# A change to a kernel

A Trainium2 kernel in raw Bass. Each change is traced through the code before it is run; then its result is given, and at the end why.

## The inputs

From the reference program:

~~~python
kernel_name = 'mk_prb_d1_jaxref_r4_5c1961'
~~~

The reference program's inputs, by name, type and shape:

~~~text
L0_attn_hidden_states: float32 [4, 1024, 256]
L0_attn_attn_norm_w: float32 [256]
L0_attn_Wq: float32 [256, 128]
L0_attn_Wk: float32 [256, 128]
L0_attn_Wv: float32 [256, 256]
L0_attn_Wg: float32 [256, 256]
L0_attn_Wgk1: float32 [256, 16]
L0_attn_Wgk2: float32 [16, 128]
L0_attn_bgk2: float32 [128]
L0_attn_gnorm_w: float32 [64]
L0_attn_Wo: float32 [256, 256]
L0_attn_mlp_norm_w: float32 [256]
L0_attn_W_gate: float32 [256, 704]
L0_attn_W_up: float32 [256, 704]
L0_attn_W_down: float32 [704, 256]
L0_ffn_norm_scale: float32 [256]
L0_ffn_w_router: float32 [8, 256]
L0_ffn_w_up: float32 [8, 1408, 256]
L0_ffn_w_down: float32 [8, 256, 704]
~~~

## The kernel

This version passes the check below. Parts that the changes do not touch are left out, as marked.

~~~python
from contextlib import ExitStack
import concourse.bass as bass
from concourse import mybir
ALU = mybir.AluOpType
ACT = mybir.ActivationFunctionType
AX = mybir.AxisListType.X
RMAX = bass.bass_isa.ReduceOp.max
F32 = mybir.dt.float32
F32R = mybir.dt.float32r
F16 = mybir.dt.float16
I32 = mybir.dt.int32
P = 128
U = 4
XS = 1024.0
WS = 8192.0
TINY = 1e-12
class Tile:
    def __init__(self, h, q):
        self.h, self.q = h, q
        self.i = h * U + q
    def back(self, k):
        d = (self.q - k) // U
        return Tile(self.h + d if d else self.h, (self.q - k) % U)
def wait(eng, sem, value):
    if isinstance(value, int) and value <= 0:
        return
    eng.wait_ge(sem, value)
def rep(ap, axis, n):
    a = ap.unsqueeze(axis)
    shape = list(a.shape)
    shape[axis] = n
    return a.to_broadcast(shape)
def program(nc, x, wqk, wvg, wgk1t, wgk2, bgk2, gnw, anw, mnw, fnw, wr, wo, wup, wdn, out):
    NTOK, D = x.shape
    NT = NTOK // P
    KD = D // P
    E = wr.shape[2]
    NH, TOPK, CH = 4, 2, 64
    DK, DV = wqk.shape[2] // 2, wvg.shape[2] // 2
    dk, dv = DK // NH, DV // NH
    QSCALE = float(dk) ** -0.5
    GSCALE = 1.0 / 16.0
    BT = 1024 // P
    R = E + 1
    NUP = wup.shape[3]
    HID = NUP // 2
    KH = (HID + P - 1) // P
    HT = HID - (KH - 1) * P
    MT = (NTOK * TOPK + E * (P - 1)) // P
    TT = NT + MT
    NSLOT = MT * P
    SL = [(0, 256), (256, 256), (512, HID - 512)]
    UPH, UPL, DNH, DNL = 0, KD * NUP, 2 * KD * NUP, 2 * KD * NUP + KH * D
    RW = DNL + KH * D
    ROW2 = NTOK + P
    assert KD == 2 and KH == 6 and NT == U * E and P == NH * dk and P == 2 * CH
    rows = nc.dram_tensor("rows", (ROW2 + NTOK, D), F32, kind="Internal").ap()
    meta = nc.dram_tensor("meta", (NSLOT, 2), I32, kind="Internal").ap()
    with ExitStack() as ctx:
        def sb(name, shape, dt=F32):
            return ctx.enter_context(nc.sbuf_tensor(name, shape, dt))
        made = {}
        def sem(name):
            if name not in made:
                made[name] = ctx.enter_context(nc.semaphore(name))
            return made[name]
        bank = [ctx.enter_context(nc.psum_tensor(f"bank{n}", [P, 512], F32)) for n in range(8)]
        ident = sb("ident", [P, P])
        ones = sb("ones", [P, P])
        tri = sb("tri", [P, P])
        fnw_sb = sb("fnw_sb", [P, KD])
# ... lines 72 to 75 left out
        ids = sb("ids", [P, TT, 2], I32)
        tab = sb("tab", [P, TT, 3])
# ... lines 78 to 81 left out
        meta_sb = sb("meta_sb", [P, MT, 2], I32)
        oneh = sb("oneh", [P, MT, E])
        iota_r = sb("iota_r", [P, E])
        ids2 = sb("ids2", [P, TT], I32)
# ... lines 86 to 90 left out
        idslot = sb("idslot", [P, U, 2], I32)
        tabslot = sb("tabslot", [P, U, 3])
        ysc = sb("ysc", [P, MT])
        xT_h = sb("xT_h", [P, 2, KD, P], F16)
        xT_l = sb("xT_l", [P, 2, KD, P], F16)
        sg = sb("sg", [P, HID])
        hid = sb("hid", [P, HID])
        hT_h = sb("hT_h", [P, KH, P], F16)
        hT_l = sb("hT_l", [P, KH, P], F16)
        yo = sb("yo", [P, U, D])
        pm = sb("pm", [P, KD])
        pmn = sb("pmn", [P, KD])
        pr = sb("pr", [P, 2])
        am = sb("am", [P, 2])
        amg = sb("amg", [P, 2])
        ia = sb("ia", [P, 2])
        am2 = sb("am2", [P, 1])
        fu = sb("fu", [P, KD])
        fd = sb("fd", [P, 1])
        wall0 = (nc.sbuf_base + 31) // 32 * 32
        wall = nc.alloc_sbuf_tensor_at("wall", [P, R, RW], F16, offset=wall0)
        assert wall0 + R * RW * 2 <= nc.sbuf_usable_end
        place = [wall0 + RW * 2]
        def over(name, shape, dt=F32):
            n = 4
            for s in shape[1:]:
                n *= s
            t = nc.alloc_sbuf_tensor_at(name, shape, dt, offset=place[0])
            place[0] += (n + 31) // 32 * 32
            assert place[0] <= wall0 + R * RW * 2
            return t
        CQ, CK, CV, CR, CO = DK, 2 * DK, 3 * DK, 3 * DK + 2 * DV, 3 * DK + 2 * DV + E
# ... lines 123 to 205 left out
        iota_e = over("iota_e", [P, E])
        iota_e8 = over("iota_e8", [P, E])
        iota_j = over("iota_j", [P, MT])
        cmp = over("cmp", [P, MT, E])
        rj = over("rj", [P, MT])
        NCST = 14 + 4 + NH + 8
        def part(r, first, n, p=P):
            return wall[0:p, bass.ds(r, 1), first:first + n].rearrange("p o n -> p (o n)")
        def up_ap(e, lo, k):
            return part(e, (UPH, UPL)[lo] + k * NUP, NUP)
        def dn_ap(e, lo):
            return part(e, (DNH, DNL)[lo], KH * D)
        def run2(eng, step):
            for q in range(U):
                step(0, q, q, 1)
            with eng.Fori(1, E - 1) as h:
                for q in range(U):
                    step(h, q, U + q, h + 1)
            for q in range(U):
                step(E - 1, q, (E - 1) * U + q, E, False)
            for q in range(U):
                step(E, q, NT + q)
            last = (TT - 1) // U
            with eng.Fori(E + 1, last) as h:
                for q in range(U):
                    step(h, q, (E + 1) * U + q)
            for i in range(last * U, TT + 4):
                step(i // U, i % U, i)
        block = ctx.enter_context(nc.Block())
        wsem = sem("weights_loaded")
        def phase1_done(eng):
            eng.wait_ge(sem("wo_done"), NT)
            eng.wait_ge(sem("n_ready"), NT)
            eng.wait_ge(sem("og1_ready"), NT)
            eng.wait_ge(sem("base_ready"), NT)
            for s in range(2):
                eng.wait_ge(sem(f"row_out{s}"), 16 * NT // 2)
                eng.wait_ge(sem(f"n_out{s}"), 16 * NT // 2)
                eng.wait_ge(sem(f"base_out{s}"), 16 * NT // 2)
        @block.sync
        def _(sp):
            for dst, src in (
                (w1r[:, :, CQ:CV], wqk.rearrange("k p n -> p k n")),
                (w1r[:, :, CV:CR], wvg.rearrange("k p n -> p k n")),
                (w1r[:, :, CR:CO], wr.rearrange("k p n -> p k n")),
                (w1r[:, :, CO:NC1], wo.rearrange("k p n -> p k n")),
                (gk1_sb[:], wgk1t), (gk2_sb[:], wgk2), (bgk[:], bgk2),
                (anw_sb[:], anw), (fnw_sb[:], fnw), (mnw_sb[:], mnw),
                (gnw_sb[0:dv, :], gnw), (gnw_sb[dv:2 * dv, :], gnw),
            ):
                sp.dma_start(dst, src).then_inc(wsem, 16)
            sp.dma_start(stage_u[:], wup[0].rearrange("k p n -> p k n")).then_inc(sem("stage_u_in"), 16)
            sp.dma_start(stage_d[:, 0:KH - 1, :], wdn[0, 0:(KH - 1) * P, :].rearrange("(c p) n -> p c n", p=P)).then_inc(sem("stage_d_in"), 16)
            sp.dma_start(stage_d[0:HT, KH - 1, :], wdn[0, (KH - 1) * P:HID, :]).then_inc(sem("stage_d_in"), 16)
            sp.wait_ge(sem("fill_ready"), 1)
            sp.dma_start(rows[NTOK:NTOK + P, :], zrow[:]).then_inc(sem("fill_out"), 16)
            def load(t):
                wait(sp, sem("xs_ready"), t.i - U + 1)
                wait(sp, sem("xr_ready"), t.i - U + 1)
                sp.dma_start(xin[:, t.q, :], x[bass.ds(t.i * P, P), :]).then_inc(sem(f"x_in{t.q}"), 16)
            def body(h, q, i):
                l = Tile(h, q)
                if i + 2 < NT:
                    load(l.back(-2))
                d = l.back(4)
                if 0 <= i - 4 < NT:
                    sp.wait_ge(sem("n_ready"), d.i + 1)
                    sp.dma_start(rows[bass.ds(d.i * P + ROW2, P), :], n_sb[:, d.q % 2, :]).then_inc(sem(f"n_out{d.q % 2}"), 16)
                    sp.wait_ge(sem("base_ready"), d.i + 1)
                    sp.dma_start(out[bass.ds(d.i * P, P), :], b_sb[:, d.q % 2, :]).then_inc(sem(f"base_out{d.q % 2}"), 16)
                if i < NT:
                    sp.wait_ge(sem("xr_ready"), l.i + 1)
                    sp.dma_start(rows[bass.ds(l.i * P, P), :], xr[:, q % 2, :]).then_inc(sem(f"row_out{q % 2}"), 16)
            def weights(e):
                sp.wait_ge(sem("up_lo"), 2 * e)
                sp.dma_start(stage_u[:], wup[bass.ds(e, 1), :, :, :].rearrange("o k p n -> p (o k) n")).then_inc(sem("stage_u_in"), 16)
                sp.wait_ge(sem("dn_lo"), e)
                sp.dma_start(stage_d[:, 0:KH - 1, :], wdn[bass.ds(e, 1), 0:(KH - 1) * P, :].rearrange("o (c p) n -> p (o c) n", p=P)).then_inc(sem("stage_d_in"), 16)
                sp.dma_start(stage_d[0:HT, KH - 1, :], wdn[bass.ds(e, 1), (KH - 1) * P:HID, :].rearrange("o p n -> (o p) n")).then_inc(sem("stage_d_in"), 16)
            load(Tile(0, 0))
            load(Tile(0, 1))
            for i in range(2 * U):
                body(i // U, i % U, i)
            with sp.Fori(2, NT // U - 1) as h:
                for q in range(U):
                    body(h, q, 2 * U + q)
            weights(1)
            for i in range(NT - U, NT + 4):
                body(i // U, i % U, i)
            with sp.Fori(2, R) as e:
                weights(e)
            for q in range(U):
                sp.wait_ge(sem(f"meta_out{q}"), 16 * NT * TOPK // U)
            sp.dma_start(meta_sb[:], meta.rearrange("(j p) c -> p j c", p=P)).then_inc(sem("meta_in"), 16)
        @block.gpsimd
        def _(pool):
            g = nc.gpsimd
            g.memset(ident[:], 0.0).then_inc(sem("cst"), 1)
            g.memset(ones[:], 1.0).then_inc(sem("cst"), 1)
            g.memset(smask[:], 1.0).then_inc(sem("cst"), 1)
            g.memset(hmask[:], 0.0).then_inc(sem("cst"), 1)
# ... lines 307 to 312 left out
            g.memset(zrow[:], 0.0).then_inc(sem("fill_ready"), 1)
            g.iota(padm[:, :, 0], pattern=[[0, MT]], base=NTOK, channel_multiplier=1).then_inc(sem("padm"), 1)
            g.memset(padm[:, :, 1], 0).then_inc(sem("padm"), 1)
            pool.wait_ge(sem("padm"), 2)
            pool.wait_ge(sem("fill_ready"), 1)
            pool.wait_ge(sem("cst"), 10)
            g.dma_start(meta.rearrange("(j p) c -> p j c", p=P), padm[:]).then_inc(sem("added"), 16)
            g.memset(stage_d[HT:P, KH - 1, :], 0.0).then_inc(sem("cst"), 1)
            pool.wait_ge(sem("cst"), 11)
            g.affine_select(out=ident[:], in_=ident[:], compare_op=ALU.not_equal, fill=1.0, base=0,
# ... lines 323 to 340 left out
            g.iota(iota_j[:], pattern=[[P, MT]], base=0, channel_multiplier=0, allow_small_or_imprecise_dtypes=True).then_inc(sem("cst"), 1)
            g.iota(ids[:, 0:NT, 0], pattern=[[P, NT]], base=ROW2, channel_multiplier=1).then_inc(sem("cst"), 1)
            g.iota(ids[:, 0:NT, 1], pattern=[[P, NT]], base=0, channel_multiplier=1).then_inc(sem("cst"), 1)
            g.memset(etab[:, 0:NT], 0).then_inc(sem("cst"), 1)
            g.iota(pairs[:, :, :, 0], pattern=[[P, NT], [0, TOPK]], base=0, channel_multiplier=1).then_inc(sem("cst"), 1)
            def allreduce(col):
                g.partition_all_reduce(am[:, col:col + 1], pr[:, col:col + 1], P, RMAX).then_inc(sem("am_up" if col == 0 else "am_dn"), 1)
            def body(h, q, i):
                l = Tile(h, q)
# ... lines 350 to 378 left out
            for i in range(2 * U):
                body(i // U, i % U, i)
                if i == 1:
                    pool.wait_ge(sem("pr_up"), 1)
                    allreduce(0)
                    pool.wait_ge(sem("pr_dn"), 1)
                    allreduce(1)
            with pool.Fori(2, NT // U) as h:
                for q in range(U):
                    body(h, q, 2 * U + q)
            for i in range(NT, NT + 4):
                body(i // U, i % U, i)
            phase1_done(pool)
            pool.wait_ge(sem("fill_out"), 16)
            pool.wait_ge(sem("added"), 16)
            pool.wait_ge(sem("slots_ready"), 2)
            def step(h, q, i, e=None, more=True):
                t = Tile(h, q)
                w = t.back(4)
                if i == NT:
                    pool.wait_ge(sem("tab_full"), 4)
                add = i >= 4 and i - 4 < TT
                if add:
                    pool.wait_ge(sem("y_ready"), w.i + 1)
                    wait(pool, sem("added"), w.i * 16 + 16)
                    g.tensor_copy(idslot[:, q, 1:2], ids2[:, bass.ds(w.i, 1)]).then_inc(sem("sid_ready"), 1)
                if i < TT:
                    wait(pool, sem("xt_done"), t.i - 3)
                    g.tensor_copy(idslot[:, q, 0:1], ids[:, bass.ds(t.i, 1), 0]).then_inc(sem("id_ready"), 1)
                if i < NT:
                    wait(pool, sem(f"meta_out{q}"), h * 16 * TOPK)
                    for k in range(TOPK):
                        g.tensor_copy(ptok[:, q, k, :], pairs[:, bass.ds(t.i, 1), k, :].rearrange("p o c -> p (o c)")).then_inc(sem("pt_ready"), 1)
                        g.tensor_copy(pslot[:, q, k:k + 1], slot_i[:, bass.ds(t.i, 1), k]).then_inc(sem("pt_ready"), 1)
                    pool.wait_ge(sem("pt_ready"), (t.i + 1) * 2 * TOPK)
                if add:
                    pool.wait_ge(sem("sid_ready"), w.i + 1)
                if e is not None and q < 2:
                    pool.wait_ge(sem("pr_up" if q == 0 else "pr_dn"), e + 1)
                if i < TT:
                    pool.wait_ge(sem("id_ready"), t.i + 1)
                    g.tensor_copy(tabslot[:, q, :], tab[:, bass.ds(t.i, 1), :].rearrange("p o c -> p (o c)")).then_inc(sem("tab_ready"), 1)
                    g.indirect_dma_start(out=xg[:, q, :], out_offset=None, in_=rows,
                                         in_offset=bass.IndirectOffsetOnAxis(ap=idslot[:, q, 0:1], axis=0)).then_inc(sem(f"x_gat{q}"), 16)
                if add:
                    g.indirect_dma_start(out=out, out_offset=bass.IndirectOffsetOnAxis(ap=idslot[:, q, 1:2], axis=0),
                                         in_=yo[:, q, :], in_offset=None, bounds_check=NTOK - 1, oob_is_err=False,
                                         compute_op=ALU.add).then_inc(sem("added"), 16)
                if i < NT:
                    for k in range(TOPK):
                        g.indirect_dma_start(out=meta, out_offset=bass.IndirectOffsetOnAxis(ap=pslot[:, q, k:k + 1], axis=0),
                                             in_=ptok[:, q, k, :], in_offset=None).then_inc(sem(f"meta_out{q}"), 16)
                if e is not None and q < 2:
                    allreduce(q)
            run2(pool, step)
            pool.wait_ge(sem("added"), 16 * TT + 16)
        @block.scalar
        def _(act):
            s = nc.scalar
            act.preload_act_table_set("natural_log_exp_and_others")
            for k in range(KD):
                act.wait_ge(sem("w1_scaled"), k + 1)
                s.activation(w1h[:, k, :], w1r[:, k, :], ACT.Copy).then_inc(sem("w1_hi"), 1)
            def hi_up(e, k):
                act.wait_ge(sem("fu_ready"), e + 1)
                s.activation(up_ap(e, 0, k), stage_u[:, k, :], ACT.Copy, scale=fu[:, k:k + 1]).then_inc(sem("up_hi"), 1)
            def hi_dn(e):
                act.wait_ge(sem("fd_ready"), e + 1)
                s.activation(dn_ap(e, 0), stage_d[:].rearrange("p c n -> p (c n)"), ACT.Copy, scale=fd[:]).then_inc(sem("dn_hi"), 1)
            def body(h, q, i):
                l = Tile(h, q)
                a, b, c, d = l.back(1), l.back(2), l.back(3), l.back(4)
                A, B, C = 0 <= i - 1 < NT, 0 <= i - 2 < NT, 0 <= i - 3 < NT
# ... lines 452 to 456 left out
                if B:
                    act.wait_ge(sem("kt_done"), b.i + 1)
                    wait(act, sem("m_done"), b.i - 1)
                    s.activation(ken[0:CH, bp, 0, :], bank[4][0:CH, P:2 * P], ACT.Copy).then_inc(sem("ken_ready"), 1)
                    s.activation(ken[CH:P, bp, 1, :], bank[4][CH:P, P:2 * P], ACT.Copy).then_inc(sem("ken_ready"), 1)
                if 0 <= i - 4 < NT:
                    act.wait_ge(sem("r2_ready"), d.i + 1)
                    wait(act, sem(f"n_out{1 - dp}"), 8 * (d.i - 1 - (1 - dp)) + 16)
                    s.activation(n_sb[:, dp, :], x2[:, dp, :], ACT.Copy, scale=r2[:, dp:dp + 1]).then_inc(sem("n_ready"), 1)
                if A:
                    act.wait_ge(sem("qk_done"), a.i + 1)
                    s.activation(au[:], bank[1][:, 0:P], ACT.Abs, bias=bgk[:]).then_inc(sem("au_ready"), 1)
                    act.wait_ge(sem("au_ready"), a.i + 1)
                    s.activation(e1[:], au[:], ACT.Exp, scale=-1.0).then_inc(sem("e1_ready"), 1)
                    act.wait_ge(sem("e1_ready"), a.i + 1)
                    wait(act, sem("gl_ready"), a.i)
                    s.activation(le[:], e1[:], ACT.Ln, bias=ones[:, 0:1]).then_inc(sem("le_ready"), 1)
                if i < NT:
                    act.wait_ge(sem("t1_done"), l.i + 1)
                    wait(act, sem("vg_done"), l.i - 1)
                    s.activation(xh[:, lp].rearrange("p k n -> p (k n)"), bank[0][:, 0:D], ACT.Copy).then_inc(sem("xh_ready"), 1)
                if C:
                    act.wait_ge(sem("t2_done"), c.i + 1)
                    wait(act, sem("wo_done"), c.i)
                    s.activation(oh_[:].rearrange("p k n -> p (k n)"), bank[6][:, 0:D], ACT.Copy).then_inc(sem("oh_ready"), 1)
                if A:
                    act.wait_ge(sem("bs_ready"), a.i + 1)
                    wait(act, sem("st_steps"), 5 * (a.i - 1))
                    s.activation(eb[:, ap, :], bs[:], ACT.Exp, scale=GSCALE).then_inc(sem("eb_ready"), 1)
                    wait(act, sem("ke_ready"), a.i)
                    s.activation(enb[:], bs[:], ACT.Exp, scale=-GSCALE).then_inc(sem("enb_ready"), 1)
                    act.wait_ge(sem("vg_done"), a.i + 1)
                    wait(act, sem("m_done"), a.i - 1)
                    wait(act, sem("o_done"), a.i - 1)
                    s.activation(v_sb[:, ap, :], bank[2][:, 0:DV], ACT.Copy).then_inc(sem("v_ready"), 1)
                    wait(act, sem("lg_ready"), a.i)
                    s.activation(eg[:], bank[2][:, DV:2 * DV], ACT.Exp, scale=-1.0).then_inc(sem("eg_ready"), 1)
                    act.wait_ge(sem("eg_ready"), a.i + 1)
                    wait(act, sem("sig_ready"), a.i)
                    s.activation(gs1[:], eg[:], ACT.Ln, bias=ones[:, 0:1]).then_inc(sem("lg_ready"), 1)
                if C:
                    act.wait_ge(sem("x2_ready"), c.i + 1)
                    s.activation(sq2[:], x2[:, cp, :], ACT.Square, accum_out=s2[:, cp:cp + 1]).then_inc(sem("s2_ready"), 1)
                if A:
                    act.wait_ge(sem("lg_ready"), a.i + 1)
                    wait(act, sem("gs_ready"), a.i)
                    s.activation(sig[:], gs1[:], ACT.Exp, scale=-1.0).then_inc(sem("sig_ready"), 1)
            for i in range(2 * U):
                body(i // U, i % U, i)
# ... lines 506 to 510 left out
            with act.Fori(2, NT // U) as h:
                for q in range(U):
                    body(h, q, 2 * U + q)
            for i in range(NT, NT + 4):
                body(i // U, i % U, i)
            act.wait_ge(sem("rt_ex"), 1)
            s.activation(ex[:].rearrange("p t e -> p (t e)"), sc2[:].rearrange("p t e -> p (t e)"), ACT.Exp).then_inc(sem("ex_ready"), 1)
            act.wait_ge(sem("rt_em2"), 1)
            s.activation(em2[:], m2[:], ACT.Exp).then_inc(sem("ex_ready"), 1)
            phase1_done(act)
            def step(h, q, i, e=None, more=True):
                t = Tile(h, q)
                u, d = t.back(1), t.back(2)
                if 0 <= i - 2 < TT:
                    act.wait_ge(sem("ht_done"), d.i + 1)
                    wait(act, sem("dn_done"), d.i)
                    s.activation(hT_h[:, 0:4, :].rearrange("p c n -> p (c n)"), bank[5][:], ACT.Copy).then_inc(sem("hth_ready"), 1)
                    s.activation(hT_h[:, 4, :], bank[6][:, 0:P], ACT.Copy).then_inc(sem("hth_ready"), 1)
                    s.activation(hT_h[0:HT, 5, :], bank[6][0:HT, P:2 * P], ACT.Copy).then_inc(sem("hth_ready"), 1)
                if i < TT:
                    act.wait_ge(sem("xt_done"), t.i + 1)
                    wait(act, sem("up_done"), 3 * (t.i - 1))
                    s.activation(xT_h[:, q % 2].rearrange("p k n -> p (k n)"), bank[0][:, 0:D], ACT.Copy, scale=XS).then_inc(sem("xth_ready"), 1)
                if 0 <= i - 1 < TT:
                    act.wait_ge(sem("tab_ready"), u.i + 1)
                    for n, (o, w) in enumerate(SL):
                        act.wait_ge(sem("up_done"), 3 * u.i + n + 1)
                        wait(act, sem("h_ready"), 3 * (u.i - 1) + n + 1)
                        s.activation(sg[:, o:o + w], bank[1 + n][:, 0:w], ACT.Silu, scale=tabslot[:, u.q, 0:1]).then_inc(sem("sg_ready"), 1)
                if e is not None:
                    if q < 2:
                        hi_up(e, q)
                    if q == 2:
                        hi_dn(e)
            run2(act, step)
        @block.vector
        def _(dve):
            v = nc.vector
            dve.wait_ge(wsem, 16 * 12)
            dve.wait_ge(sem("gk_done"), 2)
            for k in range(KD):
                v.tensor_scalar(w1r[:, k, 0:DK], bank[0][:, k * DK:(k + 1) * DK], anw_sb[:, k:k + 1], None, ALU.mult).then_inc(sem("w1_steps"), 1)
                v.tensor_scalar(w1r[:, k, CQ:CR], w1r[:, k, CQ:CR], anw_sb[:, k:k + 1], None, ALU.mult).then_inc(sem("w1_steps"), 1)
                v.tensor_scalar(w1r[:, k, CR:CO], w1r[:, k, CR:CO], fnw_sb[:, k:k + 1], None, ALU.mult).then_inc(sem("w1_steps"), 1)
                v.tensor_scalar(w1r[:, k, CO:NC1], w1r[:, k, CO:NC1], gnw_sb[:], None, ALU.mult).then_inc(sem("w1_scaled"), 1)
            for n, w in enumerate((mnw_sb, fnw_sb)):
                v.tensor_scalar(nneg[:, n, :], w[:], -1.0, None, ALU.mult).then_inc(sem("nabs_ready"), 1)
                dve.wait_ge(sem("nabs_ready"), 2 * n + 1)
                v.tensor_tensor(nabs[:, n, :], nneg[:, n, :], w[:], ALU.max).then_inc(sem("nabs_ready"), 1)
            dve.wait_ge(sem("w1_steps"), 3 * KD)
            for k in range(KD):
                dve.wait_ge(sem("w1_hi"), k + 1)
                v.tensor_tensor(w1l[:, k, :], w1r[:, k, :], w1h[:, k, :].bitcast(F32), ALU.subtract).then_inc(sem("w1_lo"), 1)
            dve.wait_ge(sem("cst"), NCST)
            def amax_up(e, n):
                dve.wait_ge(sem("stage_u_in"), (e + 1) * 16)
                v.tensor_reduce(pm[:], stage_u[:], AX, ALU.max, apply_absolute_value=True).then_inc(sem("pm_steps"), 1)
                dve.wait_ge(sem("pm_steps"), 2 * e + 1)
                v.tensor_tensor(pmn[:], pm[:], nabs[:, n, :], ALU.mult).then_inc(sem("pm_steps"), 1)
                dve.wait_ge(sem("pm_steps"), 2 * e + 2)
                v.tensor_reduce(pr[:, 0:1], pmn[:], AX, ALU.max).then_inc(sem("pr_up"), 1)
            def amax_dn(e):
                dve.wait_ge(sem("stage_d_in"), (e + 1) * 32)
                v.tensor_reduce(pr[:, 1:2], stage_d[:].rearrange("p c n -> p (c n)"), AX, ALU.max, apply_absolute_value=True).then_inc(sem("pr_dn"), 1)
            def scale_up(e, nw):
                n = sem("su_steps")
                dve.wait_ge(sem("am_up"), e + 1)
                v.tensor_scalar(amg[:, 0:1], am[:, 0:1], TINY, None, ALU.max).then_inc(n, 1)
                dve.wait_ge(n, 3 * e + 1)
                v.reciprocal(ia[:, 0:1], amg[:, 0:1]).then_inc(n, 1)
                v.tensor_scalar(ext[:, 0, bass.ds(e, 1)], amg[:, 0:1], 1.0 / (WS * XS), None, ALU.mult).then_inc(n, 1)
                dve.wait_ge(n, 3 * e + 3)
                v.tensor_scalar(fu[:], nw[:], ia[:, 0:1], WS, ALU.mult, ALU.mult).then_inc(sem("fu_ready"), 1)
                v.tensor_scalar(ext[:, 1, bass.ds(e, 1)], ia[:, 0:1], 0.5 / (WS * XS), None, ALU.mult).then_inc(sem("kap_ready"), 1)
            def scale_dn(e):
                n = sem("sd_steps")
                dve.wait_ge(sem("am_dn"), e + 1)
                v.tensor_scalar(amg[:, 1:2], am[:, 1:2], TINY, None, ALU.max).then_inc(n, 1)
                dve.wait_ge(n, 4 * e + 1)
                v.reciprocal(ia[:, 1:2], amg[:, 1:2]).then_inc(n, 1)
                v.tensor_tensor(am2[:], amg[:, 0:1], amg[:, 0:1], ALU.mult).then_inc(n, 1)
                dve.wait_ge(n, 4 * e + 3)
                v.tensor_scalar(fd[:], ia[:, 1:2], WS, None, ALU.mult).then_inc(sem("fd_ready"), 1)
                v.tensor_scalar(ext[:, 2, bass.ds(e, 1)], am2[:], amg[:, 1:2], 2.0 / WS, ALU.mult, ALU.mult).then_inc(n, 1)
            def lo_up(e, k):
                dve.wait_ge(sem("up_hi"), 2 * e + k + 1)
                v.scalar_tensor_tensor(up_ap(e, 1, k), stage_u[:, k, :], fu[:, k:k + 1], up_ap(e, 0, k), ALU.mult, ALU.subtract).then_inc(sem("up_lo"), 1)
            def lo_dn(e):
                dve.wait_ge(sem("dn_hi"), e + 1)
                v.scalar_tensor_tensor(dn_ap(e, 1), stage_d[:].rearrange("p c n -> p (c n)"), fd[:], dn_ap(e, 0), ALU.mult, ALU.subtract).then_inc(sem("dn_lo"), 1)
            def body(h, q, i):
                l = Tile(h, q)
                a, b, c = l.back(1), l.back(2), l.back(3)
                A, B, C = 0 <= i - 1 < NT, 0 <= i - 2 < NT, 0 <= i - 3 < NT
# ... lines 605 to 619 left out
                if i < NT:
                    dve.wait_ge(n, 2 * l.i + 2)
                    wait(dve, sem("sd_ready"), l.i)
                    v.tensor_scalar(ve[:, 0:1], mv[:, lp, 1:2], 1e-5, None, ALU.add).then_inc(sem("ve_ready"), 1)
                    v.tensor_scalar(ve[:, 1:2], mv[:, lp, 1:2], 1.0 + 1e-6, 1e-11, ALU.mult, ALU.add).then_inc(sem("ve_ready"), 1)
                if B:
# ... lines 626 to 678 left out
                if A:
                    dve.wait_ge(sem("eb_ready"), a.i + 1)
                    wait(dve, sem("qbd_ready"), a.i - 1)
                    wait(dve, sem("o_done"), a.i - 1)
                    v.scalar_tensor_tensor(qe[:, ap, :], bank[1][:, P:2 * P], QSCALE, eb[:, ap, :], ALU.mult, ALU.mult).then_inc(sem("qe_ready"), 1)
                    dve.wait_ge(sem("enb_ready"), a.i + 1)
                    wait(dve, sem("kt_done"), a.i - 1)
                    v.tensor_tensor(ke[:, ap, :], bank[1][:, 2 * P:3 * P], enb[:], ALU.mult).then_inc(sem("ke_ready"), 1)
                if C:
                    dve.wait_ge(sem("wo_done"), c.i + 1)
# ... lines 689 to 694 left out
                if A:
                    dve.wait_ge(sem("sig_ready"), a.i + 1)
                    wait(dve, sem("og_ready"), a.i - 1)
                    v.tensor_tensor(gs[:, ap, :], bank[2][:, DV:2 * DV], sig[:], ALU.mult).then_inc(sem("gs_ready"), 1)
            for i in range(2 * U):
                body(i // U, i % U, i)
# ... lines 701 to 717 left out
            def link(ins):
                rs[0] += 1
                ins.then_inc(sem("rt_steps"), 1)
                dve.wait_ge(sem("rt_steps"), rs[0])
            flat = lambda t: t[:].rearrange("p t e -> p (t e)")
            dve.wait_ge(sem("sc_ready"), NT)
            def pick(src, m, oh):
                link(v.tensor_reduce(m[:], src[:], AX, ALU.max))
                link(v.tensor_tensor(eqm[:], src[:], rep(m[:], 2, E), ALU.is_equal))
                link(v.scalar_tensor_tensor(key[:], eqm[:], float(-E), rep(iota_e8[:], 1, NT), ALU.mult, ALU.add))
                link(v.tensor_reduce(ix[:], key[:], AX, ALU.min))
                link(v.tensor_tensor(oh[:], rep(ix[:], 2, E), rep(iota_e[:], 1, NT), ALU.is_equal))
# ... lines 730 to 732 left out
            link(v.tensor_tensor(ohs[:], oh1[:], oh2[:], ALU.add))
            v.tensor_tensor(sc2[:], scores[:], rep(m1[:], 2, E), ALU.subtract).then_inc(sem("rt_ex"), 1)
            v.tensor_tensor(m2[:], m2[:], m1[:], ALU.subtract).then_inc(sem("rt_em2"), 1)
            dve.wait_ge(sem("px_done"), 1)
            link(v.tensor_copy(tot[:], bank[4][:, 256:512].rearrange("p (t e) -> p e t", e=E)))
# ... lines 738 to 760 left out
            link(v.tensor_scalar(rj[:], rj[:], float(E - 1), 1.0, ALU.min, ALU.add))
            v.tensor_copy(etab[:, NT:TT], rj[:]).then_inc(sem("etab_ready"), 1)
            link(v.tensor_tensor(oneh[:], rep(rj[:], 2, E), rep(iota_r[:], 1, MT), ALU.is_equal))
            dve.wait_ge(sem("kap_ready"), 1)
            dve.wait_ge(sem("sd_steps"), 4)
            for n in range(3):
                v.tensor_scalar(tab[:, 0:NT, n], ones[:, 0:NT], ext[:, n, 0:1], None, ALU.mult).then_inc(sem("tab_dense"), 1)
            link(v.tensor_copy(ids2[:, 0:NT], ids[:, 0:NT, 1]))
            amax_up(1, 1)
            phase1_done(dve)
            def step(h, q, i, e=None, more=True):
                t = Tile(h, q)
                u, d, y = t.back(1), t.back(2), t.back(3)
                if i == NT:
                    dve.wait_ge(sem("meta_in"), 16)
                    dve.wait_ge(sem("up_lo"), 2 * R)
                    dve.wait_ge(sem("kap_ready"), R)
                    dve.wait_ge(sem("sd_steps"), 4 * R)
                    prod = stage_u[:, 0, 0:MT * E].rearrange("p (j e) -> p j e", e=E)
                    for n in range(3):
                        link(v.tensor_tensor(prod, oneh[:], rep(ext[:, n, 1:R], 1, MT), ALU.mult))
                        if n < 2:
                            v.tensor_reduce(tab[:, NT:TT, n], prod, AX, ALU.add).then_inc(sem("tab_full"), 1)
                            dve.wait_ge(sem("tab_full"), n + 1)
                        else:
                            link(v.tensor_reduce(ysc[:], prod, AX, ALU.add))
                            v.tensor_tensor(tab[:, NT:TT, 2], ysc[:], meta_sb[:, :, 1].bitcast(F32), ALU.mult).then_inc(sem("tab_full"), 1)
                    v.tensor_copy(ids[:, NT:TT, 0], meta_sb[:, :, 0]).then_inc(sem("tab_full"), 1)
                    link(v.tensor_copy(ids2[:, NT:TT], meta_sb[:, :, 0]))
                if 0 <= i - 2 < TT:
                    for n, (c0, c1, rr_, b_) in enumerate(((0, 4, P, 5), (4, 5, P, 6), (5, 6, HT, 6))):
                        dve.wait_ge(sem("hth_ready"), 3 * d.i + 3)
                        f = 0 if b_ == 5 else (c0 - 4) * P
                        v.tensor_tensor(hT_l[0:rr_, c0:c1, :].rearrange("p c n -> p (c n)"), bank[b_][0:rr_, f:f + (c1 - c0) * P],
                                        hT_h[0:rr_, c0:c1, :].rearrange("p c n -> p (c n)"), ALU.subtract).then_inc(sem("htl_ready"), 1)
                if 0 <= i - 3 < TT:
                    dve.wait_ge(sem("dn_done"), y.i + 1)
                    wait(dve, sem("added"), 16 * y.i)
                    v.tensor_scalar(yo[:, y.q, :], bank[7][:, 0:D], tabslot[:, y.q, 2:3], None, ALU.mult).then_inc(sem("y_ready"), 1)
                if i < TT:
                    dve.wait_ge(sem("xth_ready"), t.i + 1)
                    v.scalar_tensor_tensor(xT_l[:, q % 2].rearrange("p k n -> p (k n)"), bank[0][:, 0:D], XS,
                                           xT_h[:, q % 2].rearrange("p k n -> p (k n)"), ALU.mult, ALU.subtract).then_inc(sem("xtl_ready"), 1)
                if e is not None:
                    if q == 0:
                        scale_up(e, fnw_sb)
                    if q == 1:
                        scale_dn(e)
                        lo_up(e, 0)
                    if q == 2:
                        lo_up(e, 1)
                    if q == 3:
                        lo_dn(e)
                if 0 <= i - 1 < TT:
                    for n, (o, w) in enumerate(SL):
                        dve.wait_ge(sem("sg_ready"), 3 * u.i + n + 1)
                        wait(dve, sem("ht_done"), u.i)
                        v.scalar_tensor_tensor(hid[:, o:o + w], bank[1 + n][:, w:2 * w], tabslot[:, u.q, 1:2], sg[:, o:o + w],
                                               ALU.mult, ALU.mult).then_inc(sem("h_ready"), 1)
                if e is not None:
                    if q == 0:
                        amax_dn(e)
                    if q == 3 and more:
                        amax_up(e + 1, 1)
            run2(dve, step)
        @block.tensor
        def _(pe):
            m = nc.tensor
            def three(outp, hi, lo, whi, wlo, first, last):
                m.matmul(outp, hi, whi, start=first, stop=False, skip_group_check=True)
                m.matmul(outp, hi, wlo, start=False, stop=False, skip_group_check=True)
                return m.matmul(outp, lo, whi, start=False, stop=last, skip_group_check=True)
            pe.wait_ge(wsem, 16 * 12)
            for k in range(KD):
                m.matmul(bank[0][:, k * DK:(k + 1) * DK], gk1_sb[:, k * P:(k + 1) * P], gk2_sb[:], start=True, stop=True).then_inc(sem("gk_done"), 1)
            pe.wait_ge(sem("cst"), NCST)
            pe.wait_ge(sem("w1_lo"), KD)
            def body(h, q, i):
                l = Tile(h, q)
                a, b, c = l.back(1), l.back(2), l.back(3)
                A, B, C = 0 <= i - 1 < NT, 0 <= i - 2 < NT, 0 <= i - 3 < NT
# ... lines 842 to 912 left out
            m.matmul(bank[4][:, 0:256], tri[:], ohs[:].rearrange("p t e -> p (t e)"), start=True, stop=True)
            m.matmul(bank[4][:, 256:512], ones[:], ohs[:].rearrange("p t e -> p (t e)"), start=True, stop=True).then_inc(sem("px_done"), 1)
            pe.wait_ge(sem("up_lo"), 2)
            pe.wait_ge(sem("dn_lo"), 1)
            def step(h, q, i, e=None, more=True):
                t = Tile(h, q)
                u, d = t.back(1), t.back(2)
                if i == NT + 1:
                    pe.wait_ge(sem("up_lo"), 2 * R)
                    pe.wait_ge(sem("dn_lo"), R)
                    pe.wait_ge(sem("etab_ready"), 1)
                if 0 <= i - 1 < TT:
                    ru = pe.value_load(etab[0:1, bass.ds(u.i, 1)], min_val=0, max_val=R - 1)
                if 0 <= i - 2 < TT:
                    rd = pe.value_load(etab[0:1, bass.ds(d.i, 1)], min_val=0, max_val=R - 1)
                if 0 <= i - 2 < TT:
                    pe.wait_ge(sem("h_ready"), 3 * d.i + 3)
                    wait(pe, sem("htl_ready"), 3 * d.i)
                    for c in range(KH):
                        w = P if c < KH - 1 else HT
                        ins = m.transpose(bank[5 + c // 4][0:w, (c % 4) * P:(c % 4 + 1) * P], hid[:, c * P:c * P + w], ident[:])
                    ins.then_inc(sem("ht_done"), 1)
                if i < TT:
                    pe.wait_ge(sem(f"x_gat{q}"), 16 * h + 16)
                    wait(pe, sem("xtl_ready"), t.i)
                    for k in range(KD):
                        ins = m.transpose(bank[0][:, k * P:(k + 1) * P], xg[:, q, k * P:(k + 1) * P], ident[:])
                    ins.then_inc(sem("xt_done"), 1)
                if 0 <= i - 1 < TT:
                    pe.wait_ge(sem("xtl_ready"), u.i + 1)
                    for n, (o, w) in enumerate(SL):
                        wait(pe, sem("h_ready"), 3 * (u.i - 1) + n + 1)
                        for k in range(KD):
                            xhi, xlo = xT_h[:, u.q % 2, k, :], xT_l[:, u.q % 2, k, :]
                            ins = three(bank[1 + n][:, 0:2 * w], xhi, xlo, part(ru, UPH + k * NUP + 2 * o, 2 * w), part(ru, UPL + k * NUP + 2 * o, 2 * w),
                                        k == 0, k == KD - 1)
                        ins.then_inc(sem("up_done"), 1)
                if 0 <= i - 2 < TT:
                    pe.wait_ge(sem("htl_ready"), 3 * d.i + 3)
                    wait(pe, sem("y_ready"), d.i)
                    for c in range(KH):
                        w = P if c < KH - 1 else HT
                        ins = three(bank[7][:, 0:D], hT_h[0:w, c, :], hT_l[0:w, c, :], part(rd, DNH + c * D, D, w), part(rd, DNL + c * D, D, w),
                                    c == 0, c == KH - 1)
                    ins.then_inc(sem("dn_done"), 1)
            run2(pe, step)
def kernel(**inputs):
# ... lines 960 to 964 left out
    B, T, D = x.shape
    chunks = lambda w: np.ascontiguousarray(w.reshape(D // P, P, w.shape[-1]))
    column = lambda w: np.ascontiguousarray(w.reshape(-1, P).T)
    H = a["attn_W_gate"].shape[1]
# ... lines 969 to 988 left out
    args = [nc.dram_tensor(f"in_{k}", v.shape, mybir.dt.from_np(v.dtype), kind="ExternalInput").ap() for k, v in arrays.items()]
    args.append(nc.dram_tensor("out_x", (B * T, D), F32, kind="ExternalOutput").ap())
# ... lines 991 to 994 left out
~~~

## The check

Each version is built for the chip and then run in the instruction-level simulator with its race detector on. The run must end, and the outputs must be finite and agree with the reference within bounds. A version can fail by a data race, a semaphore race, a deadlock, NaN or inf, wrong values, a read of memory that it has not written, or a refusal by the build. The simulator fills memory that was never written with NaN and refuses most reads of bytes that still belong to an earlier tile.

## Change 1, to the kernel above

~~~diff
--- before.py
+++ after.py
@@ -101,6 +101,7 @@
         pm = sb("pm", [P, KD])
         pmn = sb("pmn", [P, KD])
         pr = sb("pr", [P, 2])
+        prc = sb("prc", [P, 2])
         am = sb("am", [P, 2])
         amg = sb("amg", [P, 2])
         ia = sb("ia", [P, 2])
@@ -215,21 +216,21 @@
             return part(e, (UPH, UPL)[lo] + k * NUP, NUP)
         def dn_ap(e, lo):
             return part(e, (DNH, DNL)[lo], KH * D)
-        def run2(eng, step):
-            for q in range(U):
-                step(0, q, q, 1)
-            with eng.Fori(1, E - 1) as h:
+        def run2(eng, step, tail=3):
+            for i in range(2 * U):
+                step(i // U, i % U, i, i // U + 1)
+            with eng.Fori(2, E - 1) as h:
                 for q in range(U):
-                    step(h, q, U + q, h + 1)
+                    step(h, q, 2 * U + q, h + 1)
             for q in range(U):
                 step(E - 1, q, (E - 1) * U + q, E, False)
-            for q in range(U):
-                step(E, q, NT + q)
+            for i in range(NT, NT + 2 * U):
+                step(i // U, i % U, i)
             last = (TT - 1) // U
-            with eng.Fori(E + 1, last) as h:
+            with eng.Fori(E + 2, last) as h:
                 for q in range(U):
-                    step(h, q, (E + 1) * U + q)
-            for i in range(last * U, TT + 4):
+                    step(h, q, (E + 2) * U + q)
+            for i in range(last * U, TT + tail):
                 step(i // U, i % U, i)
         block = ctx.enter_context(nc.Block())
         wsem = sem("weights_loaded")
@@ -394,14 +395,19 @@
             pool.wait_ge(sem("slots_ready"), 2)
             def step(h, q, i, e=None, more=True):
                 t = Tile(h, q)
-                w = t.back(4)
-                if i == NT:
-                    pool.wait_ge(sem("tab_full"), 4)
-                add = i >= 4 and i - 4 < TT
+                x_, w = t.back(2), t.back(6)
+                def scales():
+                    g.tensor_copy(tabslot[:, x_.q, :], tab[:, bass.ds(x_.i, 1), :].rearrange("p o c -> p (o c)")).then_inc(sem("tab_ready"), 1)
+                if i == NT + 2:
+                    pool.wait_ge(sem("tab_full"), 3)
+                add = 0 <= i - 6 < TT
                 if add:
                     pool.wait_ge(sem("y_ready"), w.i + 1)
                     wait(pool, sem("added"), w.i * 16 + 16)
-                    g.tensor_copy(idslot[:, q, 1:2], ids2[:, bass.ds(w.i, 1)]).then_inc(sem("sid_ready"), 1)
+                    g.tensor_copy(idslot[:, w.q, 1:2], ids2[:, bass.ds(w.i, 1)]).then_inc(sem("sid_ready"), 1)
+                if i == NT:
+                    scales()
+                    pool.wait_ge(sem("ids_full"), 2)
                 if i < TT:
                     wait(pool, sem("xt_done"), t.i - 3)
                     g.tensor_copy(idslot[:, q, 0:1], ids[:, bass.ds(t.i, 1), 0]).then_inc(sem("id_ready"), 1)
@@ -413,24 +419,28 @@
                     pool.wait_ge(sem("pt_ready"), (t.i + 1) * 2 * TOPK)
                 if add:
                     pool.wait_ge(sem("sid_ready"), w.i + 1)
-                if e is not None and q < 2:
-                    pool.wait_ge(sem("pr_up" if q == 0 else "pr_dn"), e + 1)
                 if i < TT:
                     pool.wait_ge(sem("id_ready"), t.i + 1)
-                    g.tensor_copy(tabslot[:, q, :], tab[:, bass.ds(t.i, 1), :].rearrange("p o c -> p (o c)")).then_inc(sem("tab_ready"), 1)
+                if 0 <= i - 2 < TT and i != NT:
+                    scales()
+                if i < TT:
                     g.indirect_dma_start(out=xg[:, q, :], out_offset=None, in_=rows,
                                          in_offset=bass.IndirectOffsetOnAxis(ap=idslot[:, q, 0:1], axis=0)).then_inc(sem(f"x_gat{q}"), 16)
                 if add:
-                    g.indirect_dma_start(out=out, out_offset=bass.IndirectOffsetOnAxis(ap=idslot[:, q, 1:2], axis=0),
-                                         in_=yo[:, q, :], in_offset=None, bounds_check=NTOK - 1, oob_is_err=False,
+                    g.indirect_dma_start(out=out, out_offset=bass.IndirectOffsetOnAxis(ap=idslot[:, w.q, 1:2], axis=0),
+                                         in_=yo[:, w.q, :], in_offset=None, bounds_check=NTOK - 1, oob_is_err=False,
                                          compute_op=ALU.add).then_inc(sem("added"), 16)
                 if i < NT:
                     for k in range(TOPK):
                         g.indirect_dma_start(out=meta, out_offset=bass.IndirectOffsetOnAxis(ap=pslot[:, q, k:k + 1], axis=0),
                                              in_=ptok[:, q, k, :], in_offset=None).then_inc(sem(f"meta_out{q}"), 16)
-                if e is not None and q < 2:
-                    allreduce(q)
-            run2(pool, step)
+                if e is not None and q in (1, 2):
+                    n = q - 1
+                    pool.wait_ge(sem("pr_up" if n == 0 else "pr_dn"), e + 1)
+                    wait(pool, sem("pr_copied"), 2 * (e - 1) + n)
+                    g.tensor_tensor(prc[:, n:n + 1], pr[:, n:n + 1], ones[:, 0:1], ALU.mult).then_inc(sem("pr_copied"), 1)
+                    allreduce(n)
+            run2(pool, step, 6)
             pool.wait_ge(sem("added"), 16 * TT + 16)
         @block.scalar
         def _(act):
@@ -520,13 +530,17 @@
             phase1_done(act)
             def step(h, q, i, e=None, more=True):
                 t = Tile(h, q)
-                u, d = t.back(1), t.back(2)
+                u, d, y = t.back(1), t.back(2), t.back(3)
                 if 0 <= i - 2 < TT:
                     act.wait_ge(sem("ht_done"), d.i + 1)
                     wait(act, sem("dn_done"), d.i)
                     s.activation(hT_h[:, 0:4, :].rearrange("p c n -> p (c n)"), bank[5][:], ACT.Copy).then_inc(sem("hth_ready"), 1)
                     s.activation(hT_h[:, 4, :], bank[6][:, 0:P], ACT.Copy).then_inc(sem("hth_ready"), 1)
                     s.activation(hT_h[0:HT, 5, :], bank[6][0:HT, P:2 * P], ACT.Copy).then_inc(sem("hth_ready"), 1)
+                if 0 <= i - 3 < TT:
+                    act.wait_ge(sem("dn_done"), y.i + 1)
+                    wait(act, sem("added"), 16 * (y.i - 2))
+                    s.activation(yo[:, y.q, :], bank[7][:, 0:D], ACT.Copy, scale=tabslot[:, y.q, 2:3]).then_inc(sem("y_ready"), 1)
                 if i < TT:
                     act.wait_ge(sem("xt_done"), t.i + 1)
                     wait(act, sem("up_done"), 3 * (t.i - 1))
@@ -538,9 +552,10 @@
                         wait(act, sem("h_ready"), 3 * (u.i - 1) + n + 1)
                         s.activation(sg[:, o:o + w], bank[1 + n][:, 0:w], ACT.Silu, scale=tabslot[:, u.q, 0:1]).then_inc(sem("sg_ready"), 1)
                 if e is not None:
-                    if q < 2:
-                        hi_up(e, q)
-                    if q == 2:
+                    if q == 0:
+                        hi_up(e, 0)
+                        hi_up(e, 1)
+                    if q == 1:
                         hi_dn(e)
             run2(act, step)
         @block.vector
@@ -771,8 +786,41 @@
             def step(h, q, i, e=None, more=True):
                 t = Tile(h, q)
                 u, d, y = t.back(1), t.back(2), t.back(3)
-                if i == NT:
+                if 0 <= i - 2 < TT:
+                    for n, (c0, c1, rr_, b_) in enumerate(((0, 4, P, 5), (4, 5, P, 6), (5, 6, HT, 6))):
+                        dve.wait_ge(sem("hth_ready"), 3 * d.i + 3)
+                        f = 0 if b_ == 5 else (c0 - 4) * P
+                        v.tensor_tensor(hT_l[0:rr_, c0:c1, :].rearrange("p c n -> p (c n)"), bank[b_][0:rr_, f:f + (c1 - c0) * P],
+                                        hT_h[0:rr_, c0:c1, :].rearrange("p c n -> p (c n)"), ALU.subtract).then_inc(sem("htl_ready"), 1)
+                if i < TT:
+                    dve.wait_ge(sem("xth_ready"), t.i + 1)
+                    v.scalar_tensor_tensor(xT_l[:, q % 2].rearrange("p k n -> p (k n)"), bank[0][:, 0:D], XS,
+                                           xT_h[:, q % 2].rearrange("p k n -> p (k n)"), ALU.mult, ALU.subtract).then_inc(sem("xtl_ready"), 1)
+                if e is not None:
+                    if q == 0:
+                        scale_up(e, fnw_sb)
+                    if q == 1:
+                        scale_dn(e)
+                        lo_up(e, 0)
+                    if q == 2:
+                        lo_dn(e)
+                if 0 <= i - 1 < TT:
+                    for n, (o, w) in enumerate(SL):
+                        dve.wait_ge(sem("sg_ready"), 3 * u.i + n + 1)
+                        wait(dve, sem("ht_done"), u.i)
+                        v.scalar_tensor_tensor(hid[:, o:o + w], bank[1 + n][:, w:2 * w], tabslot[:, u.q, 1:2], sg[:, o:o + w],
+                                               ALU.mult, ALU.mult).then_inc(sem("h_ready"), 1)
+                if e is not None:
+                    if q == 0:
+                        amax_dn(e)
+                    if q == 1:
+                        lo_up(e, 1)
+                    if q == 3 and more:
+                        amax_up(e + 1, 1)
+                if i == NT - 1:
                     dve.wait_ge(sem("meta_in"), 16)
+                    v.tensor_copy(ids[:, NT:TT, 0], meta_sb[:, :, 0]).then_inc(sem("ids_full"), 1)
+                    v.tensor_copy(ids2[:, NT:TT], meta_sb[:, :, 0]).then_inc(sem("ids_full"), 1)
                     dve.wait_ge(sem("up_lo"), 2 * R)
                     dve.wait_ge(sem("kap_ready"), R)
                     dve.wait_ge(sem("sd_steps"), 4 * R)
@@ -785,43 +833,6 @@
                         else:
                             link(v.tensor_reduce(ysc[:], prod, AX, ALU.add))
                             v.tensor_tensor(tab[:, NT:TT, 2], ysc[:], meta_sb[:, :, 1].bitcast(F32), ALU.mult).then_inc(sem("tab_full"), 1)
-                    v.tensor_copy(ids[:, NT:TT, 0], meta_sb[:, :, 0]).then_inc(sem("tab_full"), 1)
-                    link(v.tensor_copy(ids2[:, NT:TT], meta_sb[:, :, 0]))
-                if 0 <= i - 2 < TT:
-                    for n, (c0, c1, rr_, b_) in enumerate(((0, 4, P, 5), (4, 5, P, 6), (5, 6, HT, 6))):
-                        dve.wait_ge(sem("hth_ready"), 3 * d.i + 3)
-                        f = 0 if b_ == 5 else (c0 - 4) * P
-                        v.tensor_tensor(hT_l[0:rr_, c0:c1, :].rearrange("p c n -> p (c n)"), bank[b_][0:rr_, f:f + (c1 - c0) * P],
-                                        hT_h[0:rr_, c0:c1, :].rearrange("p c n -> p (c n)"), ALU.subtract).then_inc(sem("htl_ready"), 1)
-                if 0 <= i - 3 < TT:
-                    dve.wait_ge(sem("dn_done"), y.i + 1)
-                    wait(dve, sem("added"), 16 * y.i)
-                    v.tensor_scalar(yo[:, y.q, :], bank[7][:, 0:D], tabslot[:, y.q, 2:3], None, ALU.mult).then_inc(sem("y_ready"), 1)
-                if i < TT:
-                    dve.wait_ge(sem("xth_ready"), t.i + 1)
-                    v.scalar_tensor_tensor(xT_l[:, q % 2].rearrange("p k n -> p (k n)"), bank[0][:, 0:D], XS,
-                                           xT_h[:, q % 2].rearrange("p k n -> p (k n)"), ALU.mult, ALU.subtract).then_inc(sem("xtl_ready"), 1)
-                if e is not None:
-                    if q == 0:
-                        scale_up(e, fnw_sb)
-                    if q == 1:
-                        scale_dn(e)
-                        lo_up(e, 0)
-                    if q == 2:
-                        lo_up(e, 1)
-                    if q == 3:
-                        lo_dn(e)
-                if 0 <= i - 1 < TT:
-                    for n, (o, w) in enumerate(SL):
-                        dve.wait_ge(sem("sg_ready"), 3 * u.i + n + 1)
-                        wait(dve, sem("ht_done"), u.i)
-                        v.scalar_tensor_tensor(hid[:, o:o + w], bank[1 + n][:, w:2 * w], tabslot[:, u.q, 1:2], sg[:, o:o + w],
-                                               ALU.mult, ALU.mult).then_inc(sem("h_ready"), 1)
-                if e is not None:
-                    if q == 0:
-                        amax_dn(e)
-                    if q == 3 and more:
-                        amax_up(e + 1, 1)
             run2(dve, step)
         @block.tensor
         def _(pe):
~~~

### Trace

1. Hunks in order.
- `prc`: a new SBUF tile, [P, 2].
- `run2`: eight steps unrolled at the front and eight at NT, loops now `Fori(2, E - 1)` and `Fori(E + 2, last)`, plus a `tail` argument.
- Pool step: the scale copy into `tabslot` now serves tile i-2 and the add serves tile i-6. `ids_full` is new, the `tab_full` wait moves to NT+2, and the allreduces move from q 0/1 to q 1/2 with a `prc` copy counted by `pr_copied`.
- ScalarE step: it takes over the write of `yo` from `bank[7]`; `hi_up` both halves at q 0, `hi_dn` at q 1.
- VectorE step: the `yo` write goes, `lo_dn` moves to q 2, `lo_up(e, 1)` to q 1, and the routed-table block moves from the start of step NT to the end of step NT-1.

2. Sizes. `bank[4][:, 256:512]` holds NT*E = 256 values and NT = 4E, so E = 8, NT = 32, R = 9. MT = (8192 + 1016)//128 = 71, TT = 103, `last` = 25. Steps run 0..7, then h = 2..6 (8..27), 28..31, 32..39, h = 10..24 (40..99), then 100 to TT + tail - 1. No step is lost or doubled. With tail 3 the last i is 105, tile 102 for i-3; with tail 6 it is 108, tile 102 for i-6. Inside the first loop the representative i is at least 8, so `0 <= i - 6` is true on every trip. `back(6)` with q = 0 gives d = -2 and slot 2, which is right.

3. `yo` slots. ScalarE writes `yo[:, y.q, :]` after `wait(act, sem("added"), 16 * (y.i - 2))`. `added` starts with 16 from the padding DMA, so 16*(y-2) means y-3 adds have landed: tiles 0..y-4. Tile y-4 is the previous user of the slot. Could two adds in flight fill the count early? No: the pool waits for `w.i * 16 + 16` before each add, so one is in flight at a time. For y = 7 the threshold is 80: the fill plus tiles 0..3.

4. `bank[7]`. The writer PE waits `y_ready` ≥ d.i, now incremented by ScalarE's reading instruction; the reader waits `dn_done` ≥ y.i+1. VectorE's `step` no longer touches the bank. The operand form, ACT.Copy from PSUM with a [P, 1] pointer scale, is legal; the Trainium skill's ScalarE page gives per-partition pointer scale and ScalarE reads PSUM.

5. `tabslot` reuse. At step i the pool writes slot (i-2)%4, last used by tile i-6. Are its readers done? In the same step, earlier, `pool.wait_ge(sem("y_ready"), w.i + 1)` with w = i-6. That ScalarE read follows `dn_done`, which follows `h_ready`, so the Silu and `hid` reads are covered too. At i = 32 the early `scales()` also stands after the add wait. For i = 2..5 the slots are first used. ScalarE reads column 2 at step y+3, having waited `tab_ready` ≥ y+1 at step y+1.

6. First read of `tab`. Before, `pr_up` ≥ 2 at i = 0 preceded the copy, and `amax_up(1, 1)` comes after the `tab_dense` writes on VectorE. That wait now stands at the end of step 1 (q = 1, e+1 = 2), and the first `scales()` is in step 2. The removed wait is therefore replaced in time. The first read of `ids2` is at i = 6, behind `y_ready`.

7. `idslot`. Column 1 of slot w.q was last read by add w-4, complete by the `added` wait. Column 0 is guarded by `xt_done` ≥ i-3. The add waits `sid_ready` and the gather `id_ready`.

8. `prc`. `allreduce` as printed still reads `pr`, so `prc` is written and never read; that yields no wrong value. Does its read of `pr` race with the later VectorE write? Copy (e, 0) is awaited by `wait(pool, sem("pr_copied"), 2 * (e - 1) + n)` before copy (e, 1), whose allreduce raises `am_dn`; VectorE's `scale_dn(e)` waits for that before `amax_up(e + 1, 1)` writes column 0. Copy (e, 1) is awaited before copy (e+1, 0), then `am_up`, then `scale_up(e+1)`, then `amax_dn(e+1)` writes column 1. Counts: e = 1 gives 0 and 1, e = 8 gives 14 and 15, with 16 in all. Operands are SBUF fp32, legal for GpSimd; `ones` is a plain `sb` tile written at the start.

9. Weight pipeline cycle. Step 4h: VectorE `scale_up(e)` waits `am_up` e+1, from pool step 4h+1, which needs `pr_up` from VectorE step 4h-1 and `y_ready` for tile 4h-5. Step 4h's `hid` needs Silu of tile 4h-1, whose scales also come in pool step 4h+1. VectorE step 4h+1 waits `am_dn`, from pool step 4h+2, which needs `pr_dn` from VectorE step 4h; nothing points back. ScalarE's `hi_dn` at step 4h+1 follows Silu of tile 4h, whose scales are in pool step 4h+2 ahead of the allreduce. `lo_up(e, 1)` at q 1 waits `up_hi` 2e+2, supplied in ScalarE step 4h. SP's `weights(e+1)` then finds `up_lo` 2(e+1) and, after q 2, `dn_lo` e+1, so `amax_up(e+1)` at q 3 gets its load.

10. The turn at NT. VectorE step 31 waits `meta_in` after its `hid` of tile 30. That needs Silu 30, needing `tab_ready` 31, produced in pool step 32. Does pool step 32 block first? `scales()` precedes `pool.wait_ge(sem("ids_full"), 2)`, and only the waits `y_ready` 27 and `added` 432 come before it. `meta_in` needs the scatters of steps 0..31, all issued by then. VectorE then does the two `ids_full` increments, and `up_lo` 18, `kap_ready` 9, `sd_steps` 36 are all from its own earlier steps. Its ScalarE counterpart for `up_hi` is already awaited, so `prod` in `stage_u` overwrites nothing live.

11. Routed scales. `tab_full` now reaches 3 (n = 0, 1, 2), and the pool waits 3 at step 34, when x_ is 32, the first routed tile. Steps 32 and 33 copy tiles 30 and 31 from the dense part, which is disjoint. `link` is called in an unrolled step, so its Python count stays in line. `ids2[:, NT:TT]` lost its `link`, but the pool reads it from i = 38, after `ids_full` 2.

12. ScalarE waits. Step i takes `y` after `hT_h` of i-2: `dn_done` for tile i-3 comes from PE step i-1, which needs `htl_ready` from VectorE step i-1 and `y_ready` from ScalarE step i-1. Its `added` wait needs the add of pool step i-1. At i = 33 that is pool step 32, waiting on VectorE step 31, which does not need ScalarE step 33. No cycle appears. `fu` is rewritten only after `lo_up(e, 1)` saw `up_hi` 2e+2.

13. Space grows by one padded tile; the total cannot be formed, since many allocations are left out.

14. Weighing: no fault was found. The riskiest access is the `tabslot` and `yo` reuse at longer distance, closed by `y_ready` ≥ w.i+1 and `16 * (y.i - 2)`; the NT handover is closed by `scales()` standing ahead of `ids_full`. The forecast is a pass, with some doubt left for unseen lines.

Verdict before the run: it passes the check (chance of passing: 87 in 100).

### Result

The version passed the check.

## Why change 1 passed

A near version deadlocked:

~~~text
DeadlockException: Deadlock detected!
simulate(): machine quiescent with 5 timeline(s) still parked — deadlock:
  Core 0: DVE waits for ACT, ACT waits for PL, PL waits for DVE.
  The program has branches, so an instruction said to be still to come may never run.
  Core 0: DVE is stuck at I-4827 (EventSemaphore, just before kernel.py:808): sg_ready (Sem200) is 90 and must be >= 91. ACT I-2815 (Activation, kernel.py:550) would add 1, but comes 1 instruction after I-2814, where ACT is stuck; 50 more instructions would add to it.
[cut]
~~~

From that version to this one:

~~~diff
--- before.py
+++ after.py
@@ -397,6 +397,6 @@
                 t = Tile(h, q)
                 x_, w = t.back(2), t.back(6)
-                if i == NT:
-                    pool.wait_ge(sem("ids_full"), 2)
+                def scales():
+                    g.tensor_copy(tabslot[:, x_.q, :], tab[:, bass.ds(x_.i, 1), :].rearrange("p o c -> p (o c)")).then_inc(sem("tab_ready"), 1)
                 if i == NT + 2:
                     pool.wait_ge(sem("tab_full"), 3)
@@ -406,4 +406,7 @@
                     wait(pool, sem("added"), w.i * 16 + 16)
                     g.tensor_copy(idslot[:, w.q, 1:2], ids2[:, bass.ds(w.i, 1)]).then_inc(sem("sid_ready"), 1)
+                if i == NT:
+                    scales()
+                    pool.wait_ge(sem("ids_full"), 2)
                 if i < TT:
                     wait(pool, sem("xt_done"), t.i - 3)
@@ -419,6 +422,6 @@
                 if i < TT:
                     pool.wait_ge(sem("id_ready"), t.i + 1)
-                if 0 <= i - 2 < TT:
-                    g.tensor_copy(tabslot[:, x_.q, :], tab[:, bass.ds(x_.i, 1), :].rearrange("p o c -> p (o c)")).then_inc(sem("tab_ready"), 1)
+                if 0 <= i - 2 < TT and i != NT:
+                    scales()
                 if i < TT:
                     g.indirect_dma_start(out=xg[:, q, :], out_offset=None, in_=rows,
~~~

The change could most easily have broken at the turn to routed tiles. VectorE step 31 (i = NT - 1) first forms `hid` for tile 30, waiting `sg_ready` ≥ 3·30 + 1 = 91; only afterwards does it write the routed ids and raise `ids_full` to 2. ScalarE's Silu for tile 30 needs `tab_ready` ≥ 31, and that count comes from pool step 32, because the scale copy now trails by two tiles. Pool step 32 must also wait `ids_full` ≥ 2 before it reads routed `ids`. Placing `scales()` ahead of `pool.wait_ge(sem("ids_full"), 2)` keeps this acyclic; `and i != NT` stops a second copy.

The near version waited on `ids_full` at the top of step NT and copied later. Its message shows the ring: DVE, ACT and PL wait on one another, with `sg_ready` at 90 needing 91, exactly tile 30's first slice. The cut message does not print the waits of ACT and PL; from the code they are likely `tab_ready` and `ids_full`.

The deciding rule comes from the code: on an in-order engine, a wait must stand after every increment that its own producer depends on. The waits ahead of `scales()` in step 32, `y_ready` ≥ 27 and `added` ≥ 432, need nothing from VectorE's code after tile 30's `hid`.

On a chip. No chip run of this version is shown, and a pass in the simulator leaves that open.

The trace in hindsight. The forecast was right. Step 10 decided it: it derived Silu 30, `tab_ready` 31, pool step 32, and `scales()` ahead of `ids_full`, which is the ring in the near run's message. Step 12 closed ScalarE's side: at i = 33, y = 30 needs `added` 448, the fill plus tiles 0..26, and tile 26 is added in pool step 32. The pass settles, for the simulator, step 13's open space total and the spacing of `yo` and `tabslot`.

To carry over. When a change delays a producer copy by some tiles and moves a table build to the end of the consumer's last step, check at the handover trip that the producer's new wait stands after the copy which that same consumer step still needs.
